# A change to a kernel

A Trainium2 kernel in raw Bass. Each change is traced through the code before it is run; then its result is given, and at the end why.

## The inputs

From the reference program:

~~~python
kernel_name = 'mk_flamingo_gated_d2_seqx_r8_1e4a97'
~~~

The reference program's inputs, by name, type and shape:

~~~text
x: float32 [16, 256, 128]
ctx_1024: float32 [16, 64, 128]
mask_BxS2_if1: int32 [16, 64]
mask_BxS2_ik0: int32 [16, 64]
g_xattn: float32 [2]
g_ffn: float32 [2]
L0_xattn_Wq: float32 [128, 128]
L0_xattn_Wk: float32 [128, 128]
L0_xattn_Wv: float32 [128, 128]
L0_xattn_Wo: float32 [128, 128]
L0_ffn_wqkv: float32 [2, 128, 1536]
L0_ffn_q_scale: float32 [2, 64]
L0_ffn_k_scale: float32 [2, 64]
L0_ffn_wo: float32 [2, 512, 128]
L0_ffn_ln_g: float32 [2, 128]
L0_ffn_ln_b: float32 [2, 128]
L0_ffn_w1: float32 [2, 128, 682]
L0_ffn_b1: float32 [2, 682]
L0_ffn_w2: float32 [2, 341, 128]
L0_ffn_b2: float32 [2, 128]
L1_xattn_Wq: float32 [128, 128]
L1_xattn_bq: float32 [128]
L1_xattn_Wk: float32 [128, 128]
L1_xattn_bk: float32 [128]
L1_xattn_Wv: float32 [128, 128]
L1_xattn_bv: float32 [128]
L1_xattn_Wfc: float32 [128, 128]
L1_xattn_bfc: float32 [128]
L1_ffn_router_w: float32 [8, 128]
L1_ffn_w1: float32 [128, 1536]
L1_ffn_w2: float32 [1536, 128]
~~~

## The kernel

This version passes the check below. Parts that the changes do not touch are left out, as marked.

~~~python
from contextlib import ExitStack
import numpy as np
import concourse.bass as bass
from concourse import mybir
F32 = mybir.dt.float32
F32R = mybir.dt.float32r
BF16 = mybir.dt.bfloat16
I32 = mybir.dt.int32
U32 = mybir.dt.uint32
ALU = mybir.AluOpType
ACT = mybir.ActivationFunctionType
AX_X = mybir.AxisListType.X
P = 128
D = 128
B, S, SC = 16, 256, 64
T = B * S // P
UPS = S // P
XH, XD = 16, 8
XP = XH // 2
HALF = D // 2
LH, LD, WIN = 8, 64, 64
LP = LH // 2
INNER = LH * LD
QK_SCALE = 8
HID = 341
HCH = [128, 128, 85]
EW = [128] * 4 + [256] * 4
E = len(EW)
CH = sum(EW) // P
UNROLL = 4
AWAY = -2.0e38
LOCAL_AWAY = -1.0e24
PADDED = -1.0e38
def position_tables():
# ... lines 35 to 40 left out
    base = (half + f(0.4 * LD)) / f(1.4 * LD)
    power = (t - f(S // 2)) / f(WIN // 2)
    sc = np.power(base[None, :], power[:, None])
    sc = np.concatenate([sc, sc], -1).astype(f)
    cos, sin = np.cos(fr).astype(f), np.sin(fr).astype(f)
    sgn = np.concatenate([-np.ones(LD // 2, f), np.ones(LD // 2, f)])
    c = np.stack([cos * sc * f(QK_SCALE), cos / sc], 1)
    s = np.stack([sin * sc * sgn * f(QK_SCALE), sin / sc * sgn], 1)
    lay = lambda a: a.reshape(UPS, P, 2, LD).transpose(1, 0, 2, 3).reshape(P, -1).astype(f)
    return lay(c), lay(s)
def constants():
    f = np.float32
    p = np.arange(P)
    cos, sin = position_tables()
    own = (p[:, None] % HALF // XD == np.arange(XH // 2)[None, :]).astype(f)
    tri = np.zeros((P, P), f)
    tri[HALF, :] = 1
    tri[HALF + 1:, 0:WIN - 1] = np.eye(WIN - 1)
    k = np.arange(SC)
    causal = np.zeros((P, SC), f)
    causal[HALF + 1:] = np.where(k[None, :] > k[:SC - 1, None], AWAY, 0)
    half = (p[:, None] // SC == np.arange(2)[None, :]).astype(f)
    iota = np.broadcast_to(np.arange(E, dtype=f), (P, E))
    own_pad = own.copy()
    own_pad[HALF] = 1
    c32 = np.concatenate([np.eye(P, dtype=f), own, own_pad, half, iota, cos, sin, tri, causal], 1)
    x, q = p // WIN, p % WIN
    m = np.zeros((P, UPS, 2, WIN), f)
    k = np.arange(WIN)
    for u in range(UPS):
        for w in (2 * u, 2 * u + 1):
            for slot, kw in enumerate(local_keys(w)):
                rel = None if kw is None else k[None, :] + (kw - w) * WIN - q[:, None]
                bad = np.ones((P, WIN), bool) if rel is None else (rel > 0) | (rel < -WIN)
                m[:, u, slot] = np.where((x == w % 2)[:, None], np.where(bad, LOCAL_AWAY, 0), m[:, u, slot])
    c16 = np.concatenate([np.eye(P, dtype=f), m.reshape(P, -1)], 1)
    return np.ascontiguousarray(c32), np.ascontiguousarray(c16.astype(f))
def local_keys(w):
    return (w, w - 1 if w else None) if w % 2 == 0 else (w - 1, w)
def after(eng, sem, count):
    if count > 0:
        eng.wait_ge(sem, count)
def settle(eng, totals):
    for sem, count in totals:
        eng.wait_ge(sem, count)
class Shared:
    def __init__(self, nc, a, out, ctx):
        self.nc, self.a, self.out, self.ctx = nc, a, out, ctx
        def sb(name, cols, dt=F32, rows=P):
            return ctx.enter_context(nc.sbuf_tensor(name, [rows, cols], dt))
        self.x, self.y = sb("x", T * D), sb("y", T * D)
        self.c32 = sb("c32", a["c32"].shape[1])
        self.c16 = sb("c16", a["c16"].shape[1], BF16)
        c32, c16 = self.c32, self.c16
# ... lines 95 to 100 left out
        self.iota = c32[:, o:o + E]
        o += E
        self.cos_t, self.sin_t = c32[:, o:o + nt], c32[:, o + nt:o + 2 * nt]
        o += 2 * nt
        self.tri, self.causal = c32[:, o:o + P], c32[:, o + P:o + P + SC]
        self.ident16 = c16[:, 0:P]
        self.lmask = c16[:, P:].rearrange("p (u n) -> p u n", u=UPS)
        self.small = sb("small", 64)
        small = self.small
        self.neg_half, self.one = small[:, 0:1], small[:, 1:2]
        self.tg, self.graw = small[:, 2:6], small[:, 6:10]
        self.bq, self.bk, self.bvc = small[:, 10:12], small[:, 12:14], small[:, 14:15]
        self.wq = [sb(f"wq{l}", 2 * D) for l in range(2)]
# ... lines 114 to 126 left out
        self.s_aw, self.s_mw, self.s_ew = (ctx.enter_context(nc.semaphore(i)) for i in ("aw", "mw", "ew"))
        self.n_aw, self.n_mw = 16 * 8, 16 * 13
    def sem(self, name):
        return self.ctx.enter_context(self.nc.semaphore(name))
def tok(t, n):
    return t[:, D * n:D * n + D]
def col(v):
    return v.rearrange("(p o) -> p o", o=1)
def load_twice(eng, dst, src, signal):
    for e in range(2):
        eng.dma_start(dst.rearrange("p (i e c) -> p i e c", i=2, e=2)[:, :, e, :], src.rearrange("p (i c) -> p i c", i=2))\
            .then_inc(signal, 16)
def load_bias_twice(eng, dst, src, signal):
    for e in range(2):
        for i in range(2):
            eng.dma_start(dst[HALF * e:HALF * e + HALF, i:i + 1], col(src[HALF * i:HALF * i + HALF])).then_inc(signal, 16)
class Phase:
    def __init__(self, g, name):
        self.g, self.name = g, name
        self.mem, self.taken = ExitStack(), [{}, {}]
    def sb(self, label, cols, dt=F32, rows=P):
        return self.mem.enter_context(self.g.nc.sbuf_tensor(f"{self.name}_{label}", [rows, cols], dt))
    def many(self, label, n, cols, dt=F32):
        return [self.sb(f"{label}{i}", cols, dt) for i in range(n)]
    def bank(self, label, at, n=1):
        with ExitStack() as mem:
            if at:
                mem.enter_context(self.g.nc.psum_tensor(f"{self.name}_{label}_below", [P, 512 * at], F32))
            return mem.enter_context(self.g.nc.psum_tensor(f"{self.name}_{label}", [P, 512 * n], F32))
    def take(self, pe, l, label):
        for sem, count in self.taken[l][label]:
            pe.wait_ge(sem, count)
    def close(self):
        self.mem.close()
def load_attention_weights(eng, g, l, part):
    a, (i, j) = g.a, divmod(part - 2, 3)
    if part == 0:
        src, dst = a["L0_ffn_wqkv"][l], g.wqkv[:, :]
    elif part == 1:
        src, dst = a["L0_ffn_wo"][l].rearrange("(c p) d -> p c d", p=P), g.lwo[:, :].rearrange("p (c d) -> p c d", d=D)
    else:
        v, lo = a[("L0_ffn_q_scale", "L0_ffn_k_scale")[i]][l], (LD * i, 2 * LD + LD * i, 2 * LD + LD * i + LD // 2)[j]
        of = (slice(0, LD), slice(LD // 2, LD), slice(0, LD // 2))[j]
        src, dst = v[of].partition_broadcast(P), g.scl[:, lo:lo + of.stop - of.start]
    eng.dma_start(dst, src).then_inc(g.s_aw, 16)
def load_mlp_weights(sp, g, l):
    a, bias = g.a, g.a["L0_ffn_b1"][l]
    sp.dma_start(g.mw1[:, :], a["L0_ffn_w1"][l]).then_inc(g.s_mw, 16)
    sp.dma_start(g.vec[:, 0:1], col(a["L0_ffn_ln_g"][l])).then_inc(g.s_mw, 16)
    sp.dma_start(g.vec[:, 1:2], col(a["L0_ffn_ln_b"][l])).then_inc(g.s_mw, 16)
    for c, k in enumerate(HCH):
        sp.dma_start(g.mw2[0:k, D * c:D * c + D], a["L0_ffn_w2"][l][P * c:P * c + k, :]).then_inc(g.s_mw, 16)
        sp.dma_start(g.vec[0:k, 2 + c:3 + c], col(bias[P * c:P * c + k])).then_inc(g.s_mw, 16)
        sp.dma_start(g.vec[0:k, 5 + c:6 + c], col(bias[HID + P * c:HID + P * c + k])).then_inc(g.s_mw, 16)
    sp.dma_start(g.mw2[HCH[2]:HCH[2] + 1, 2 * D:3 * D], a["L0_ffn_b2"][l].rearrange("(o d) -> o d", o=1)).then_inc(g.s_mw, 16)
def load_expert_weights(sp, g):
    a = g.a
    sp.dma_start(g.w1[:, :], a["L1_ffn_w1"]).then_inc(g.s_ew, 16)
    sp.dma_start(g.rw[:, :], a["router_wT"]).then_inc(g.s_ew, 16)
    sp.dma_start(g.w2[:, :].rearrange("p (c d) -> p c d", d=D), a["L1_ffn_w2"].rearrange("(c p) d -> p c d", p=P))\
        .then_inc(g.s_ew, 16)
class Norm:
    def __init__(self, g, name):
        self.g = g
        self.s_st, self.s_rs, self.s_nm = (g.sem(f"{name}_{i}") for i in ("stats", "rstd", "norm"))
    def stats(self, v, k, t, src):
        after(v, self.s_nm, k - 1)
        v.bn_stats(t[:, 0:6], src).then_inc(self.s_st, 1)
        v.wait_ge(self.s_st, 2 * k + 1)
        v.bn_aggr(t[:, 6:8], t[:, 0:6]).then_inc(self.s_st, 1)
    def rstd(self, g, k, t):
        g.wait_ge(self.s_st, 2 * k + 2)
        after(g, self.s_nm, k - 1)
        g.tensor_scalar(t[:, 8:9], t[:, 7:8], 1e-5, None, ALU.add).then_inc(self.s_rs, 1)
        g.wait_ge(self.s_rs, 2 * k + 1)
        g.tensor_tensor(t[:, 9:10], t[:, 8:9], self.g.neg_half, ALU.pow).then_inc(self.s_rs, 1)
    def norm(self, v, k, t, dst, src):
        v.wait_ge(self.s_rs, 2 * k + 2)
        v.tensor_scalar(dst, src, t[:, 6:7], t[:, 9:10], ALU.subtract, ALU.mult).then_inc(self.s_nm, 1)
class Setup(Phase):
# ... lines 207 to 221 left out
        self.ps_a, self.ps_b, self.ps_c = self.bank("ps_a", 0, 2), self.bank("ps_b", 2, 2), self.bank("ps_c", 6, 2)
# ... lines 223 to 225 left out
    def totals(self):
        return [(self.s_key, 48), (self.s_val, 16), (self.s_id, 16), (self.s_tri, 16), (self.s_row0, 16), (self.s_row1, 16),
                (self.s_mc, 32), (self.s_g, 32), (self.s_val1, 16), (self.s_key1, 32), (self.s_bk, 80), (self.s_bq, 64), (self.s_rest, 32),
                (self.s_clear, 2), (self.s_tanh, 1), (self.s_c16, 1), (self.s_k, 4), (self.s_ks, 4), (self.s_kl, 4), (self.s_md, 4),
                (self.s_mk, 2), (self.s_km0, 2), (self.s_mr, 1), (self.s_vp, 4), (self.s_ve, 4), (self.s_vq, 4), (self.s_v1, 4)]
    def load_x(self, sp, i):
        lo, hi = self.x_parts[i:i + 2]
        sp.dma_start(self.g.x[:, D * lo:D * hi].rearrange("p (t d) -> p t d", d=D),
                     self.g.a["x"].rearrange("b (u p) d -> p (b u) d", p=P)[:, lo:hi, :]).then_inc(self.s_x[i], 16)
# ... lines 235 to 263 left out
    def product_k(self, pe, l, i):
        for j in range(2):
            at = slice(512 * j, 512 * j + 512)
            m = pe.matmul(self.ps_k[l][i][:, at], self.g.wk[l][:, P * i:P * i + P], self.ctxT[:, at], start=True, stop=True)
        m.then_inc(self.s_k, 1)
    def product_v(self, pe, l, q, ps):
        for i in range(4):
            b = 4 * q + i
            for lo, at, n in ((0, SC * b - SC, P),) if b else ((0, SC * (B - 1), SC), (SC, 0, SC)):
                m = pe.matmul(ps[lo:lo + n, D * i:D * i + D], self.ctxT[:, at:at + n], self.wv[l][:, :], start=True, stop=True)
        return m
# ... lines 275 to 297 left out
    def loads(self, act):
        g, a = self.g, self.g.a
        load_twice(act, g.wk[0][:, :], a["L0_xattn_WkT"], self.s_key)
        act.dma_start(self.wv[0][:, :], a["L0_xattn_WvT"]).then_inc(self.s_val, 16)
        load_twice(act, g.wq[0][:, :], a["L0_xattn_WqT"], self.s_wq[0])
    def copy_k(self, act, l, i):
        act.wait_ge(self.s_k, 2 * l + i + 1)
        act.activation(self.g.kT[l][:, B * SC * i:B * SC * i + B * SC], self.ps_k[l][i][:, :], ACT.Identity,
                       bias=self.g.bk[:, i:i + 1] if l else 0.0).then_inc(self.s_ks, 1)
        if not l:
            act.activation(self.g.kTm[0:HALF, B * SC * i:B * SC * i + B * SC], self.ps_k[l][i][0:HALF, :], ACT.Copy)\
                .then_inc(self.s_km0, 1)
    def scalar(self, act, l, s):
# ... lines 311 to 314 left out
        if s in (3, 4):
            for q in (2 * s - 6, 2 * s - 5):
                act.wait_ge(self.s_vq, q + 1)
                act.activation(g.vall[1][:, 512 * q:512 * q + 512], self.ps_v1[q], ACT.Copy).then_inc(self.s_v1, 1)
        if s == 2:
            act.wait_ge(self.s_bk, 80)
            for i in range(2):
                self.copy_k(act, 1, i)
        if s == 5:
            act.wait_ge(self.s_g, 32)
            act.activation(g.tg, g.graw, ACT.Tanh).then_inc(self.s_tanh, 1)
    def small_parts(self, v, l, i):
        v.wait_ge(self.s_ks, 2 * l + i + 1)
        low, src = self.g.kT[l][HALF:P, B * SC * i:B * SC * i + B * SC], self.ps_k[l][i][HALF:P, :]
        if l:
            v.scalar_tensor_tensor(out=low, in0=src, scalar=self.g.bk[HALF:P, i:i + 1], in1=low, op0=ALU.add, op1=ALU.subtract)\
                .then_inc(self.s_kl, 1)
        else:
            v.tensor_tensor(low, src, low, ALU.subtract).then_inc(self.s_kl, 1)
    def masked_v(self, v, q):
        g = self.g
        v.wait_ge(self.s_vp, q + 1)
        v.tensor_tensor(g.vall[0][:, 512 * q:512 * q + 512].rearrange("p (b d) -> p b d", d=D),
                        self.ps_v0[q].rearrange("p (b d) -> p b d", d=D),
                        self.maskw[:, 4 * q:4 * q + 4].unsqueeze(2).broadcast_to([P, 4, D]), ALU.mult).then_inc(self.s_ve, 1)
    def vector(self, v, l, s):
        g = self.g
        if s == -3:
            v.wait_ge(self.s_row0, 16)
            self.pad_row(v, 0)
            v.wait_ge(self.s_mc, 32)
            v.tensor_scalar(g.maskc[:, :], self.maskci[:, :], 0.0, None, ALU.not_equal).then_inc(self.s_md, 1)
            for rows, to, at in ((slice(SC, P), slice(0, B), slice(0, B)), (slice(0, SC), slice(1, B), slice(0, B - 1)),
                                 (slice(0, SC), slice(0, 1), slice(B - 1, B))):
                v.tensor_scalar(self.maskw[rows, to], self.maskci[rows, at], 0.0, None, ALU.not_equal).then_inc(self.s_md, 1)
        if s == 0:
            for i in range(2):
# ... lines 352 to 364 left out
    def pad_row(self, v, l):
        row = slice(HALF, HALF + 1)
        for i in range(2):
            v.tensor_scalar(self.g.kTm[row, B * SC * i:B * SC * i + B * SC], self.g.mask1[row, :] if l else self.maski[0][row, :], 0.0,
                            -1e10 * XD ** 0.5 if l else PADDED, ALU.is_equal, ALU.mult).then_inc(self.s_mk, 1)
# ... lines 370 to 375 left out
        c, wait = divmod(s - 2 * T - 8, 3)
# ... lines 377 to 390 left out
LAG = 8
class Cross(Phase):
# ... lines 393 to 405 left out
        self.on, self.onT = self.many("on", 2, D), self.many("onT", 2, D)
        self.st, self.stat = self.many("st", 4, 32), self.many("stat", 2, 2 * XH)
# ... lines 408 to 411 left out
    def rooted(self, l, n):
        return 3 * ((T + LAG) * l + n + 1)
    def sync(self, sp, l, s):
        if s == 0 and not l:
            for part in range(8):
                load_attention_weights(sp, self.g, 0, part)
            load_mlp_weights(sp, self.g, 0)
    def tensor(self, pe, l, s):
        g = self.g
        ps_s, ps_t, ps_x, ps_q, ps_o, ps_w = self.banks[l]
# ... lines 422 to 571 left out
        ps_s, _, _, ps_q, ps_o, ps_w = self.banks[l]
# ... lines 573 to 666 left out
    def gpsimd(self, p, l, s):
# ... lines 668 to 709 left out
        if 0 <= n < T:
# ... lines 711 to 729 left out
            p.wait_ge(self.s_kb, k + 1)
def load_shifted(sp, h, s_d, src, n, k):
    r = n % UNROLL
    sp.dma_start(h[r][:, 0:64], src[:, D * n:D * n + 64]).then_inc(s_d[r], 16)
    sp.dma_start(h[r][1:P, 64:D], src[0:P - 1, D * n + 64:D * n + D]).then_inc(s_d[r], 16)
    if n % 2:
        sp.dma_start(h[r][0:1, 64:D], src[P - 1:P, D * n - 64:D * n]).then_inc(s_d[r], 16)
def landed(k):
    return (48 if k % 2 else 32) * (k // UNROLL + 1)
class Local(Phase):
    def __init__(self, g):
        super().__init__(g, "a")
        self.mem = g.ctx
        self.s_tab, self.s_z, self.s_h, self.s_hc, self.s_vc, self.s_t, self.s_kc, self.s_s, self.s_en, self.s_et, self.s_o, \
            self.s_oc, self.s_y, self.s_yc, self.s_qk, self.s_v, self.s_sq, self.s_r, self.s_ss, self.s_n, self.s_hr, \
            self.s_wh, self.s_wr, self.s_nq, self.s_qc, self.s_mx, self.s_e, self.s_ec = (g.sem(f"a_{i}") for i in (
                "tab", "z", "h", "hc", "vc", "t", "kc", "s", "en", "et", "o", "oc", "y", "yc", "qk", "v", "sq", "r", "ss", "n",
                "hr", "wh", "wr", "nq", "qc", "mx", "e", "ec"))
        self.s_d, self.s_vx = [g.sem(f"a_d{i}") for i in range(UNROLL)], [g.sem(f"a_vx{i}") for i in range(2)]
        nt = UPS * 2 * LD
        self.rtab = self.sb("rtab", 2 * nt)
        self.h = self.many("h", UNROLL, D)
        self.hT, self.hTr = self.many("hT", UNROLL, D, F32R), self.many("hTr", UNROLL, D, F32R)
        self.wqh, self.wqr = self.sb("wqh", 3 * INNER, F32R), self.sb("wqr", 3 * INNER, F32R)
        self.sq = self.sb("sq", 2 * INNER)
        self.rot, self.rot2 = self.many("rot", 2, 2 * INNER), self.sb("rot2", 2 * INNER)
        self.stat = self.many("stat", UNROLL, 64)
# ... lines 757 to 760 left out
    def late(self):
        self.mem = ExitStack()
        self.qT = self.many("qT", 2, LP * P)
        self.kTr = self.many("kTr", 2, LP * S)
        self.vt, self.vx = self.many("vt", UNROLL, INNER), self.many("vx", 2, INNER)
        self.e, self.eT = self.many("e", 2, LP * 2 * P), self.many("eT", 2, LP * 2 * P)
        self.oT = self.many("oT", 2, INNER)
    def sync(self, sp, l, s):
# ... lines 769 to 771 left out
        if 0 <= n < T:
            k = T * l + n
            if l:
                sp.wait_ge(self.mlp.s_yc, n + 1)
            else:
                sp.wait_ge(self.cross.s_yn, n + 1)
            after(sp, self.s_h, k - UNROLL + 1)
            load_shifted(sp, self.h, self.s_d, self.g.y, n, k)
        if s == 16 and l:
            sp.wait_ge(self.mlp.s_y, T)
            sp.wait_ge(self.mlp.s_ac, 3 * T)
            load_mlp_weights(sp, self.g, 1)
        if s == 20 and l:
            load_expert_weights(sp, self.g)
    def project_h(self, pe, dst, n, lo):
        h, hr = self.hT[n % UNROLL], self.hTr[n % UNROLL]
        pe.matmul(dst, h[:, :], self.wqh[:, lo:lo + 512], start=True, stop=False)
        pe.matmul(dst, h[:, :], self.wqr[:, lo:lo + 512], start=False, stop=False)
        return pe.matmul(dst, hr[:, :], self.wqh[:, lo:lo + 512], start=False, stop=True)
    def scores(self, pe, ps_s, pair, e, x, u, b):
        rows, at = slice(LD * e, LD * e + LD), P * (LP * e + pair)
        ky = self.kTr[b % 2][rows, S * pair:S * pair + S].rearrange("p (w k) -> p w k", k=WIN)
        own, other = local_keys(2 * u + x)
        if other is None:
            ky = ky[:, own:own + 1, :].broadcast_to([LD, 2, WIN])
        elif other < own:
            ky = ky[:, other:own + 1, :][:, ::-1, :]
        else:
            ky = ky[:, own:other + 1, :]
        dst = ps_s[WIN * x:WIN * x + WIN, at:at + P].rearrange("p (w k) -> p w k", k=WIN)
        return pe.matmul(dst, self.qT[u][rows, P * pair + WIN * x:P * pair + WIN * x + WIN], ky, start=False, stop=(pair == LP - 1))
    def tensor(self, pe, l, s):
        g = self.g
        ps_qk, ps_t, ps_a, ps_b, ps_s = self.banks[l]
        end = T * l + T
        if s == 0:
            if not l:
                settle(pe, self.setup.totals())
            pe.wait_ge(self.s_wh, l + 1)
            pe.wait_ge(self.s_wr, l + 1)
        n = s - 4
        if 0 <= n < T:
# ... lines 814 to 816 left out
            if n == 0:
                self.take(pe, l, "b")
            self.project_h(pe, ps_b[:, :], n, 1024).then_inc(self.s_v, 1)
        n = s - 7
        if 0 <= n < T:
            k = T * l + n
            pe.wait_ge(self.s_oc, k + 1)
            after(pe, self.s_yc, k)
            pe.wait_ge(self.s_hc, min(k + 7, end))
            pe.wait_ge(self.s_hr, min(k + 7, end))
            for pair in range(LP):
                m = pe.matmul(ps_a[:, 0:D], self.oT[n % 2][:, P * pair:P * pair + P], g.lwo[:, D * pair:D * pair + D],
# ... lines 829 to 831 left out
        if 0 <= n < T:
            k, u, b = T * l + n, n % 2, n // 2
            pe.wait_ge(self.s_qc, k + 1)
            pe.wait_ge(self.s_kc, k + 1)
            after(pe, self.s_e, 8 * k)
            if n == 0:
                self.take(pe, l, "s")
            for e in range(2):
                pe.matmul(ps_s[:, 512 * e:512 * e + 512], g.ident16, g.lmask[:, u, :].unsqueeze(1).broadcast_to([P, LP, P]),
                          start=True, stop=False)
            for pair in range(LP):
                for e in range(2):
                    for x in range(2):
                        m = self.scores(pe, ps_s, pair, e, x, u, b)
            m.then_inc(self.s_s, 1)
        n = s - 1
        if 0 <= n < T:
# ... lines 849 to 853 left out
            if n == 0:
                self.take(pe, l, "qk")
            self.project_h(pe, ps_qk[:, 0:INNER], n, 0).then_inc(self.s_qk, 1)
        n = s - 3
        if 0 <= n < T:
            k = T * l + n
            pe.wait_ge(self.s_n, 4 * k + 4)
            pe.wait_ge(self.s_nq, k + 1)
            after(pe, self.s_ec, k - 2)
            after(pe, self.s_qc, k)
            after(pe, self.s_kc, k)
            if n == 0:
                self.take(pe, l, "t")
# ... lines 867 to 870 left out
        if 0 <= n < T:
            k = T * l + n
            pe.wait_ge(self.s_d[n % UNROLL], landed(k))
            after(pe, self.s_hc, k)
            after(pe, self.s_hr, k)
# ... lines 876 to 878 left out
            pe.transpose(ps_a[:, 0:P], self.h[n % UNROLL][:, :], g.ident).then_inc(self.s_h, 1)
        n = s - 6
        if 0 <= n < T:
            k, u, b = T * l + n, n % 2, n // 2
            pe.wait_ge(self.s_ec, k + 1)
            if u:
                pe.wait_ge(self.s_vx[0], k // 2 + 1)
                pe.wait_ge(self.s_vx[1], k // 2 + 1)
            pe.wait_ge(self.s_vc, min(k + 3, end))
            for pair in range(LP):
                for x in range(2):
                    vv = self.vx[b % 2] if 2 * u + x == 2 else self.vt[n % UNROLL]
                    for e in range(2):
                        at = P * (LP * e + pair) + WIN * x
                        m = pe.matmul(ps_b[LD * e:LD * e + LD, P * pair + WIN * x:P * pair + WIN * x + WIN],
                                      vv[:, P * pair + LD * e:P * pair + LD * e + LD],
                                      self.eT[u][:, at:at + WIN], start=True, stop=True)
            m.then_inc(self.s_o, 1)
        n = s - 5
        if 0 <= n < T:
            k = T * l + n
            pe.wait_ge(self.s_en, k + 1)
            pe.wait_ge(self.s_qc, min(k + 3, end))
            pe.wait_ge(self.s_kc, min(k + 3, end))
            for i in range(2 * LP):
                m = pe.transpose(ps_t[:, P * i:P * i + P], self.e[n % 2][:, P * i:P * i + P], g.ident)
            m.then_inc(self.s_et, 1)
        n = s - 1
        if 0 <= n < T:
            k = T * l + n
            after(pe, self.s_sq, 2 * k)
            after(pe, self.s_r, 4 * k)
            self.project_h(pe, ps_qk[:, INNER:], n, INNER).then_inc(self.s_qk, 1)
    def scalar(self, act, l, s):
        g = self.g
        ps_qk, ps_t, ps_a, ps_b, ps_s = self.banks[l]
        if s == -3:
            if not l:
                settle(act, self.setup.totals())
            act.wait_ge(g.s_aw, g.n_aw * (l + 1))
            act.activation(self.wqh[:, :], g.wqkv[:, :], ACT.Copy).then_inc(self.s_wh, 1)
        n = s - 4
        if 0 <= n < T:
            k, u, b = T * l + n, n % 2, n // 2
            rows = slice(0, WIN) if u else slice(WIN, P)
            act.wait_ge(self.s_v, k + 1)
            after(act, self.s_o, k - 2)
            act.activation(self.vx[b % 2][rows, :], ps_b[rows, :], ACT.Copy).then_inc(self.s_vx[u], 1)
            act.activation(self.vt[n % UNROLL][:, :], ps_b[:, :], ACT.Copy).then_inc(self.s_vc, 1)
        n = s - 1
        if 0 <= n < T:
            k = T * l + n
            act.wait_ge(self.s_qk, 2 * k + 1)
            after(act, self.s_ss, k)
            act.activation(self.sq[:, 0:INNER], ps_qk[:, 0:INNER], ACT.Square).then_inc(self.s_sq, 1)
        n = s - 3
        if 0 <= n < T:
            k, u, b = T * l + n, n % 2, n // 2
            act.wait_ge(self.s_t, k + 1)
            after(act, self.s_s, k - 2)
            act.activation(self.kTr[b % 2][:, :].rearrange("p (r t) -> p r t", t=S)[:, :, P * u:P * u + P],
                           ps_t[:, 512:1024].rearrange("p (r t) -> p r t", t=P), ACT.Copy).then_inc(self.s_kc, 1)
        n = s
        if 0 <= n < T:
            k = T * l + n
            act.wait_ge(self.s_h, k + 1)
            after(act, self.s_v, k - UNROLL + 1)
            act.activation(self.hT[n % UNROLL][:, :], ps_a[:, 0:P], ACT.Copy).then_inc(self.s_hc, 1)
        n = s - 4
        if 0 <= n < T:
            k, stat = T * l + n, self.stat[n % UNROLL]
            act.wait_ge(self.s_mx, 3 * k + 2)
            after(act, self.s_et, k - 1)
            for i in range(2 * LP):
                e, pair = divmod(i, LP)
                root = 48 + 2 * pair + e
                act.activation(self.e[n % 2][:, P * i:P * i + P], ps_s[:, P * i:P * i + P], ACT.Exp, bias=stat[:, 24 + i:25 + i],
                               scale=stat[:, root:root + 1], accum_out=stat[:, 8 + i:9 + i]).then_inc(self.s_e, 1)
        n = s - 1
        if 0 <= n < T:
            k = T * l + n
            act.wait_ge(self.s_qk, 2 * k + 2)
            after(act, self.s_ss, k)
            act.activation(self.sq[:, INNER:], ps_qk[:, INNER:], ACT.Square).then_inc(self.s_sq, 1)
        n = s - 5
        if 0 <= n < T:
            k = T * l + n
            act.wait_ge(self.s_et, k + 1)
            after(act, self.s_o, k - 1)
            act.activation(self.eT[n % 2][:, :], ps_t[:, :], ACT.Copy).then_inc(self.s_ec, 1)
    def rotate(self, v, ps_qk, n, k, i):
        nt, at, u = UPS * 2 * LD, slice(INNER * i, INNER * i + INNER), n % 2
        qk, out1, out2 = (t[:, at].rearrange("p (h d) -> p h d", d=LD) for t in (ps_qk, self.rot[u], self.rot2))
        lo = 2 * LD * u + LD * i
        cos_, sin_ = self.rtab[:, lo:lo + LD], self.rtab[:, nt + lo:nt + lo + LD]
        v.tensor_tensor(out1, qk, cos_.unsqueeze(1).broadcast_to([P, LH, LD]), ALU.mult).then_inc(self.s_r, 1)
        swapped = qk.rearrange("p h (o d) -> p h o d", o=2)[:, :, ::-1, :]
        v.tensor_tensor(out2.rearrange("p h (o d) -> p h o d", o=2), swapped,
                        sin_.rearrange("p (o d) -> p o d", o=2).unsqueeze(1).broadcast_to([P, LH, 2, LD // 2]), ALU.mult)\
            .then_inc(self.s_r, 1)
    def vector(self, v, l, s):
        g = self.g
        ps_qk, ps_t, ps_a, ps_b, ps_s = self.banks[l]
# ... lines 982 to 992 left out
        if s == -2:
            v.wait_ge(self.s_wh, l + 1)
            v.tensor_tensor(self.wqr[:, :], g.wqkv[:, :], self.wqh[:, :], ALU.subtract).then_inc(self.s_wr, 1)
        n = s - 5
        if 0 <= n < T:
            k, stat = T * l + n, self.stat[n % UNROLL]
            v.wait_ge(self.s_e, 8 * k + 8)
            v.reciprocal(stat[:, 16:24], stat[:, 8:16]).then_inc(self.s_mx, 1)
        n = s - 7
        if 0 <= n < T:
            v.wait_ge(self.s_y, T * l + n + 1)
            v.tensor_tensor(tok(g.y, n), ps_a[:, 0:D], tok(g.y, n), ALU.add).then_inc(self.s_yc, 1)
        n = s - 2
        if 0 <= n < T:
            k = T * l + n
            v.wait_ge(self.s_sq, 2 * k + 2)
            after(v, self.s_n, 4 * (k - 4) + 2)
            v.reduce_sum(self.stat[n % UNROLL][:, 32:48], self.sq[:, :].rearrange("p (h d) -> p h d", d=LD), axis=AX_X)\
                .then_inc(self.s_ss, 1)
        n = s - 4
        if 0 <= n < T:
            k, stat = T * l + n, self.stat[n % UNROLL]
            v.wait_ge(self.s_s, k + 1)
            after(v, self.s_en, k - 3)
            v.tensor_reduce(stat[:, 0:8], ps_s[:, :].rearrange("p (r k) -> p r k", k=P), AX_X, ALU.max, negate=True)\
                .then_inc(self.s_mx, 1)
            v.wait_ge(self.s_mx, 3 * k + 1)
            v.wait_ge(self.s_n, 4 * k + 2)
            v.tensor_tensor(stat[:, 24:32].rearrange("p (e r) -> p e r", e=2), stat[:, 0:8].rearrange("p (e r) -> p e r", e=2),
                            stat[:, 48:56].rearrange("p (r e) -> p e r", e=2), ALU.mult).then_inc(self.s_mx, 1)
        n = s - 3
        if 0 <= n < T:
            k = T * l + n
            v.wait_ge(self.s_t, k + 1)
            after(v, self.s_s, k - 1)
            v.tensor_copy(self.qT[n % 2][:, :], ps_t[:, 0:512]).then_inc(self.s_qc, 1)
        n = s - 2
        if 0 <= n < T:
            k = T * l + n
            v.wait_ge(self.s_sq, 2 * k + 2)
            after(v, self.s_t, k - 1)
            after(v, self.s_n, 4 * (k - 1) + 3)
            self.rotate(v, ps_qk, n, k, 1)
        n = s - 6
        if 0 <= n < T:
            k = T * l + n
            v.wait_ge(self.s_o, k + 1)
            after(v, self.s_y, k - 1)
            v.tensor_copy(self.oT[n % 2][:, :], ps_b[:, :]).then_inc(self.s_oc, 1)
        n = s
        if 0 <= n < T:
# ... lines 1044 to 1048 left out
        if 0 <= n < T:
            k = T * l + n
            v.wait_ge(self.s_sq, 2 * k + 1)
            after(v, self.s_t, k - 1)
            after(v, self.s_nq, k)
            self.rotate(v, ps_qk, n, k, 0)
        n = s - 1
        if 0 <= n < T:
            k, r = T * l + n, self.rot[n % 2][:, 0:INNER]
            v.wait_ge(self.s_r, 4 * k + 2)
            v.tensor_tensor(r, r, self.rot2[:, 0:INNER], ALU.add).then_inc(self.s_nq, 1)
    def clear(self, p):
        for t in self.h[::UPS]:
            p.memset(t[0:1, 64:D], 0.0).then_inc(self.s_z, 1)
        p.wait_ge(self.s_z, 2)
    def gpsimd(self, p, l, s):
        g = self.g
        if s == -3 and not l:
            settle(p, self.setup.totals())
            self.clear(p)
            self.mlp.clear(p)
        n = s - 5
        if 0 <= n < T:
            k = T * l + n
            p.wait_ge(self.s_mx, 3 * k + 3)
            e3 = self.e[n % 2][:, :].rearrange("p (r k) -> p r k", k=P)
            p.tensor_tensor(e3, e3, self.stat[n % UNROLL][:, 16:24].unsqueeze(2).broadcast_to([P, 8, P]), ALU.mult)\
                .then_inc(self.s_en, 1)
        n = s - 2
        if 0 <= n < T:
            k, t = T * l + n, self.stat[n % UNROLL]
            r = self.rot[n % 2][:, INNER:]
            p.wait_ge(self.s_ss, k + 1)
            p.tensor_scalar(t[:, 32:48], t[:, 32:48], 1e-24, None, ALU.max).then_inc(self.s_n, 1)
            p.wait_ge(self.s_n, 4 * k + 1)
            after(p, self.s_e, 8 * (k - 3))
            p.tensor_tensor(t[:, 48:64], t[:, 32:48], g.neg_half.broadcast_to([P, 16]), ALU.pow).then_inc(self.s_n, 1)
            p.wait_ge(self.s_r, 4 * k + 4)
            p.tensor_tensor(r, r, self.rot2[:, INNER:], ALU.add).then_inc(self.s_n, 1)
        n = s - 2
        if 0 <= n < T:
            k, t = T * l + n, self.stat[n % UNROLL]
            p.wait_ge(self.s_n, 4 * k + 3)
            r = self.rot[n % 2][:, INNER:].rearrange("p (h d) -> p h d", d=LD)
            p.tensor_tensor(r, r, t[:, 56:64].unsqueeze(2).broadcast_to([P, LH, LD]), ALU.mult).then_inc(self.s_n, 1)
class Mlp(Phase):
    def __init__(self, g):
        super().__init__(g, "f")
        self.mem = g.ctx
        self.s_z, self.s_t, self.s_hc, self.s_g, self.s_a, self.s_y, self.s_yc, self.s_gl, self.s_ac, self.s_up = (
            g.sem(f"f_{i}") for i in ("z", "t", "hc", "g", "a", "y", "yc", "gl", "ac", "up"))
        self.s_d = [g.sem(f"f_d{i}") for i in range(UNROLL)]
# ... lines 1101 to 1108 left out
    def sync(self, sp, l, s):
        if s == 0 and not l:
            sp.wait_ge(self.s_z, 2)
        n = s
        if 0 <= n < T:
            k = T * l + n
            sp.wait_ge(self.local.s_yc, k + 1)
            after(sp, self.ln.s_nm, k - UNROLL + 1)
            load_shifted(sp, self.h, self.s_d, self.g.y, n, k)
# ... lines 1118 to 1228 left out
    def clear(self, p):
        for t in self.h[::UPS]:
            p.memset(t[0:1, 64:D], 0.0).then_inc(self.s_z, 1)
        p.wait_ge(self.s_z, 2)
        for t in self.act:
            p.memset(t[64:P, 2 * P:3 * P], 1.0).then_inc(self.s_z, 1)
        p.wait_ge(self.s_z, 4)
    def gpsimd(self, p, l, s):
        n = s - 2
        if 0 <= n < T:
            self.ln.rstd(p, T * l + n, self.st[n % 2])
        if l and 13 <= s < 17:
            self.experts.low(p, s - 13)
class Experts(Phase):
# ... lines 1243 to 1253 left out
        self.probs, self.ri = self.sb("rt", 8 * 64), self.many("ri", 2, E, U32)
        own = self.sb("up", CH * 512)
        self.up = [[(g.y if c < 8 else g.vall[0])[:, 512 * (c % 8):512 * (c % 8) + 512] for c in range(CH)],
                   [own[:, 512 * c:512 * c + 512] for c in range(CH)]]
# ... lines 1258 to 1261 left out
    def results(self, n):
        return self.ps_z if n > T - 4 and n % 2 else self.ps_y
    def rt(self, n):
        return self.probs[:, 64 * (n % 8):64 * (n % 8) + 64]
    def sync(self, sp, l, s):
        g = self.g
        n = s - 8
        if 0 <= n < T:
            sp.wait_ge(self.s_up, n + 1)
            sp.dma_start(g.out.rearrange("b s d -> (b s) d")[P * n:P * n + P, :], tok(g.x, n)).then_inc(self.s_out, 16)
        if n == T - 1:
            sp.wait_ge(self.s_out, 16 * T)
    def rounded(self, act, i):
        at = slice(CH * P // 4 * i, CH * P // 4 * i + CH * P // 4)
        if i == 0:
            act.wait_ge(self.g.s_ew, 48)
        act.activation(self.w1h[:, at], self.g.w1[:, at], ACT.Copy).then_inc(self.s_wh, 1)
    def low(self, p, i):
        at = slice(CH * P // 4 * i, CH * P // 4 * i + CH * P // 4)
        p.wait_ge(self.s_wh, i + 1)
        p.tensor_tensor(self.w1l[:, at], self.g.w1[:, at], self.w1h[:, at], ALU.subtract).then_inc(self.s_wl, 1)
# ... lines 1283 to 1365 left out
        rt, t, ti = self.rt(n), self.rt(i), self.ri[i % 2]
# ... lines 1367 to 1411 left out
    def gpsimd(self, p, l, s):
# ... lines 1413 to 1417 left out
        if 0 <= n < T:
# ... lines 1419 to 1425 left out
            p.wait_ge(self.s_comb, 4 * n + 3)
            p.tensor_tensor(t[:, 40:48], t[:, 24:32], t[:, 32:40], ALU.add).then_inc(self.s_comb, 1)
def build(nc, a, out):
    with ExitStack() as ctx:
# ... lines 1430 to 1434 left out
        local, mlp = Local(g), Mlp(g)
# ... lines 1436 to 1440 left out
        cross.mlp, local.cross, local.mlp, mlp.local, mlp.experts, experts.cross = mlp, cross, mlp, local, experts, cross
        cross.taken[0] = {"x": [], "q": [], "s": [(setup.s_ve, 4)], "t": [(setup.s_v1, 2)],
                          "o": [(setup.s_v1, 3)], "w": [(setup.s_v1, 4)]}
        local.taken[0] = {"a": [(cross.s_hc, T)], "qk": [(cross.s_sm, 2 * T)], "t": [(cross.s_tc, T)],
                          "b": [(cross.s_qc, T), (cross.s_qr, T)],
                          "s": [(cross.s_oc, T), (cross.s_on, 2 * T), (cross.s_nc, T), (cross.s_up, T)]}
        for l in range(2):
            k = T * (l + 1)
            mlp.taken[l] = {"x": [(local.s_sq, 2 * k), (local.s_r, 4 * k)], "g": [(local.s_e, 8 * k)],
                            "a": [(local.s_ec, k), (local.s_qc, k), (local.s_kc, k)],
                            "y": [(local.s_yc, k), (local.s_oc, k), (local.s_vc, k)] + [(s, k // 2) for s in local.s_vx]}
        local.taken[1] = {"qk": [(mlp.s_gl, 3 * T)], "a": [(mlp.s_hc, T)], "b": [(mlp.s_hc, T)], "t": [(mlp.s_ac, 3 * T)],
                          "s": [(mlp.s_yc, T)]}
        cross.taken[1] = {"x": [(mlp.s_hc, 2 * T)], "q": [(mlp.s_hc, 2 * T)], "s": [(mlp.s_gl, 6 * T)], "t": [(mlp.s_ac, 6 * T)],
                          "o": [(mlp.s_yc, 2 * T)], "w": [(mlp.s_yc, 2 * T)]}
        experts.taken[0] = {"x": [(cross.s_hc, 2 * T)], "r": [(cross.s_qc, 2 * T), (cross.s_qr, 2 * T)],
                            "h": [(cross.s_sm, 4 * T), (cross.s_oc, 2 * T), (cross.s_on, 4 * T)], "y": [(cross.s_tc, 2 * T)]}
# ... lines 1458 to 1463 left out
        def turn(step):
            live = [x for x in stages if x[2] - 15 <= step]
            for j in (0, 3, 5):
                if stages[j + 2][2] - 3 <= step < stages[j + 2][2] + 8:
                    return live
            return reversed(stages)
        block = ctx.enter_context(nc.Block())
        @block.sync
        def _(sp):
            for step in steps:
                for stage, l, start in turn(step):
                    stage.sync(sp, l, step - start)
        @block.tensor
        def _(pe):
            for step in steps:
                for stage, l, start in turn(step):
                    stage.tensor(pe, l, step - start)
        @block.scalar
        def _(act):
            setup.loads(act)
            for step in steps:
                for stage, l, start in turn(step):
                    stage.scalar(act, l, step - start)
        @block.vector
        def _(v):
            for step in steps:
                for stage, l, start in turn(step):
                    stage.vector(v, l, step - start)
        @block.gpsimd
        def _(p):
            for step in steps:
                for stage, l, start in turn(step):
                    stage.gpsimd(p, l, step - start)
_AS_IS = ["x", "mask_BxS2_if1", "mask_BxS2_ik0", "g_xattn", "g_ffn", "L0_ffn_wqkv", "L0_ffn_q_scale", "L0_ffn_k_scale",
          "L0_ffn_wo", "L0_ffn_ln_g", "L0_ffn_ln_b", "L0_ffn_w1", "L0_ffn_b1", "L0_ffn_w2", "L0_ffn_b2", "L1_xattn_bq",
          "L1_xattn_bk", "L1_xattn_bv", "L1_xattn_bfc", "L1_ffn_w1", "L1_ffn_w2"]
_TRANSPOSED = {"L0_xattn_WqT": "L0_xattn_Wq", "L0_xattn_WkT": "L0_xattn_Wk", "L0_xattn_WvT": "L0_xattn_Wv",
               "L0_xattn_WoT": "L0_xattn_Wo", "L1_xattn_WqT": "L1_xattn_Wq", "L1_xattn_WkT": "L1_xattn_Wk",
               "L1_xattn_WvT": "L1_xattn_Wv", "L1_xattn_WfcT": "L1_xattn_Wfc", "router_wT": "L1_ffn_router_w"}
def kernel(**inputs):
# ... lines 1504 to 1512 left out
    for name, v in arrays.items():
        key = f"in_{name}_dram"
        sent[key] = v
        args[name] = nc.dram_tensor(key, v.shape, mybir.dt.from_np(v.dtype), kind="ExternalInput").ap()
    out = nc.dram_tensor("out_0_dram", (B, S, D), F32, kind="ExternalOutput").ap()
# ... lines 1518 to 1521 left out
~~~

## The check

Each version is built for the chip and then run in the instruction-level simulator with its race detector on. The run must end, and the outputs must be finite and agree with the reference within bounds. A version can fail by a data race, a semaphore race, a deadlock, NaN or inf, wrong values, a read of memory that it has not written, or a refusal by the build. The simulator fills memory that was never written with NaN and refuses most reads of bytes that still belong to an earlier tile.

## Change 1, to the kernel above

~~~diff
--- before.py
+++ after.py
@@ -22,6 +22,8 @@
 LP = LH // 2
 INNER = LH * LD
 QK_SCALE = 8
+ROOT_SHIFT = 16
+NORM_CAP = 2.0 ** 48
 HID = 341
 HCH = [128, 128, 85]
 EW = [128] * 4 + [256] * 4
@@ -44,8 +46,9 @@
     sc = np.concatenate([sc, sc], -1).astype(f)
     cos, sin = np.cos(fr).astype(f), np.sin(fr).astype(f)
     sgn = np.concatenate([-np.ones(LD // 2, f), np.ones(LD // 2, f)])
-    c = np.stack([cos * sc * f(QK_SCALE), cos / sc], 1)
-    s = np.stack([sin * sc * sgn * f(QK_SCALE), sin / sc * sgn], 1)
+    up = f(2.0 ** (ROOT_SHIFT // 2))
+    c = np.stack([cos * sc * f(QK_SCALE), cos / sc], 1) * up
+    s = np.stack([sin * sc * sgn * f(QK_SCALE), sin / sc * sgn], 1) * up
     lay = lambda a: a.reshape(UPS, P, 2, LD).transpose(1, 0, 2, 3).reshape(P, -1).astype(f)
     return lay(c), lay(s)
 def constants():
@@ -64,15 +67,15 @@
     own_pad = own.copy()
     own_pad[HALF] = 1
     c32 = np.concatenate([np.eye(P, dtype=f), own, own_pad, half, iota, cos, sin, tri, causal], 1)
-    x, q = p // WIN, p % WIN
-    m = np.zeros((P, UPS, 2, WIN), f)
+    q = p % WIN
+    m = np.zeros((P, UPS, 2, 2, WIN), f)
     k = np.arange(WIN)
     for u in range(UPS):
         for w in (2 * u, 2 * u + 1):
             for slot, kw in enumerate(local_keys(w)):
                 rel = None if kw is None else k[None, :] + (kw - w) * WIN - q[:, None]
                 bad = np.ones((P, WIN), bool) if rel is None else (rel > 0) | (rel < -WIN)
-                m[:, u, slot] = np.where((x == w % 2)[:, None], np.where(bad, LOCAL_AWAY, 0), m[:, u, slot])
+                m[:, u, w % 2, slot] = np.where(bad, LOCAL_AWAY, 0)
     c16 = np.concatenate([np.eye(P, dtype=f), m.reshape(P, -1)], 1)
     return np.ascontiguousarray(c32), np.ascontiguousarray(c16.astype(f))
 def local_keys(w):
@@ -104,7 +107,7 @@
         o += 2 * nt
         self.tri, self.causal = c32[:, o:o + P], c32[:, o + P:o + P + SC]
         self.ident16 = c16[:, 0:P]
-        self.lmask = c16[:, P:].rearrange("p (u n) -> p u n", u=UPS)
+        self.lmask = c16[:, P:].rearrange("p (u x n) -> p u x n", u=UPS, x=2)
         self.small = sb("small", 64)
         small = self.small
         self.neg_half, self.one = small[:, 0:1], small[:, 1:2]
@@ -323,6 +326,7 @@
         if s == 5:
             act.wait_ge(self.s_g, 32)
             act.activation(g.tg, g.graw, ACT.Tanh).then_inc(self.s_tanh, 1)
+            act.preload_act_table_set("natural_log_exp_and_others")
     def small_parts(self, v, l, i):
         v.wait_ge(self.s_ks, 2 * l + i + 1)
         low, src = self.g.kT[l][HALF:P, B * SC * i:B * SC * i + B * SC], self.ps_k[l][i][HALF:P, :]
@@ -742,9 +746,9 @@
         self.mem = g.ctx
         self.s_tab, self.s_z, self.s_h, self.s_hc, self.s_vc, self.s_t, self.s_kc, self.s_s, self.s_en, self.s_et, self.s_o, \
             self.s_oc, self.s_y, self.s_yc, self.s_qk, self.s_v, self.s_sq, self.s_r, self.s_ss, self.s_n, self.s_hr, \
-            self.s_wh, self.s_wr, self.s_nq, self.s_qc, self.s_mx, self.s_e, self.s_ec = (g.sem(f"a_{i}") for i in (
+            self.s_wh, self.s_wr, self.s_nq, self.s_qc, self.s_mx, self.s_e, self.s_ec, self.s_rt = (g.sem(f"a_{i}") for i in (
                 "tab", "z", "h", "hc", "vc", "t", "kc", "s", "en", "et", "o", "oc", "y", "yc", "qk", "v", "sq", "r", "ss", "n",
-                "hr", "wh", "wr", "nq", "qc", "mx", "e", "ec"))
+                "hr", "wh", "wr", "nq", "qc", "mx", "e", "ec", "rt"))
         self.s_d, self.s_vx = [g.sem(f"a_d{i}") for i in range(UNROLL)], [g.sem(f"a_vx{i}") for i in range(2)]
         nt = UPS * 2 * LD
         self.rtab = self.sb("rtab", 2 * nt)
@@ -777,6 +781,13 @@
                 sp.wait_ge(self.cross.s_yn, n + 1)
             after(sp, self.s_h, k - UNROLL + 1)
             load_shifted(sp, self.h, self.s_d, self.g.y, n, k)
+        n = s - 4
+        if 0 <= n < T:
+            k, u, b = T * l + n, n % 2, n // 2
+            rows = slice(0, WIN) if u else slice(WIN, P)
+            sp.wait_ge(self.s_vc, k + 1)
+            after(sp, self.s_o, k - 2 - u)
+            sp.dma_start(self.vx[b % 2][rows, :], self.vt[n % UNROLL][rows, :]).then_inc(self.s_vx[u], 16)
         if s == 16 and l:
             sp.wait_ge(self.mlp.s_y, T)
             sp.wait_ge(self.mlp.s_ac, 3 * T)
@@ -837,8 +848,10 @@
             if n == 0:
                 self.take(pe, l, "s")
             for e in range(2):
-                pe.matmul(ps_s[:, 512 * e:512 * e + 512], g.ident16, g.lmask[:, u, :].unsqueeze(1).broadcast_to([P, LP, P]),
-                          start=True, stop=False)
+                for x in range(2):
+                    quarter = slice(LD * e, LD * e + LD)
+                    pe.matmul(ps_s[WIN * x:WIN * x + WIN, 512 * e:512 * e + 512], g.ident16[quarter, quarter],
+                              g.lmask[quarter, u, x, :].unsqueeze(1).broadcast_to([LD, LP, P]), start=True, stop=False)
             for pair in range(LP):
                 for e in range(2):
                     for x in range(2):
@@ -857,7 +870,7 @@
         n = s - 3
         if 0 <= n < T:
             k = T * l + n
-            pe.wait_ge(self.s_n, 4 * k + 4)
+            pe.wait_ge(self.s_n, 2 * k + 2)
             pe.wait_ge(self.s_nq, k + 1)
             after(pe, self.s_ec, k - 2)
             after(pe, self.s_qc, k)
@@ -882,8 +895,8 @@
             k, u, b = T * l + n, n % 2, n // 2
             pe.wait_ge(self.s_ec, k + 1)
             if u:
-                pe.wait_ge(self.s_vx[0], k // 2 + 1)
-                pe.wait_ge(self.s_vx[1], k // 2 + 1)
+                pe.wait_ge(self.s_vx[0], 16 * (k // 2 + 1))
+                pe.wait_ge(self.s_vx[1], 16 * (k // 2 + 1))
             pe.wait_ge(self.s_vc, min(k + 3, end))
             for pair in range(LP):
                 for x in range(2):
@@ -919,18 +932,28 @@
             act.activation(self.wqh[:, :], g.wqkv[:, :], ACT.Copy).then_inc(self.s_wh, 1)
         n = s - 4
         if 0 <= n < T:
-            k, u, b = T * l + n, n % 2, n // 2
-            rows = slice(0, WIN) if u else slice(WIN, P)
+            k = T * l + n
             act.wait_ge(self.s_v, k + 1)
             after(act, self.s_o, k - 2)
-            act.activation(self.vx[b % 2][rows, :], ps_b[rows, :], ACT.Copy).then_inc(self.s_vx[u], 1)
             act.activation(self.vt[n % UNROLL][:, :], ps_b[:, :], ACT.Copy).then_inc(self.s_vc, 1)
+        n = s - 2
+        if 0 <= n < T:
+            k, t = T * l + n, self.stat[n % UNROLL]
+            if l and n == 0:
+                act.preload_act_table_set("natural_log_exp_and_others")
+            act.wait_ge(self.s_ss, 2 * k + 2)
+            act.activation(t[:, 32:48], t[:, 32:48], ACT.Ln, scale=2.0 ** ROOT_SHIFT).then_inc(self.s_rt, 1)
         n = s - 1
         if 0 <= n < T:
             k = T * l + n
             act.wait_ge(self.s_qk, 2 * k + 1)
-            after(act, self.s_ss, k)
+            after(act, self.s_ss, 2 * k - 1)
             act.activation(self.sq[:, 0:INNER], ps_qk[:, 0:INNER], ACT.Square).then_inc(self.s_sq, 1)
+        n = s - 2
+        if 0 <= n < T:
+            k, t = T * l + n, self.stat[n % UNROLL]
+            act.wait_ge(self.s_rt, 2 * k + 1)
+            act.activation(t[:, 48:64], t[:, 32:48], ACT.Exp, scale=-0.5).then_inc(self.s_rt, 1)
         n = s - 3
         if 0 <= n < T:
             k, u, b = T * l + n, n % 2, n // 2
@@ -958,7 +981,7 @@
         if 0 <= n < T:
             k = T * l + n
             act.wait_ge(self.s_qk, 2 * k + 2)
-            after(act, self.s_ss, k)
+            after(act, self.s_ss, 2 * k - 1)
             act.activation(self.sq[:, INNER:], ps_qk[:, INNER:], ACT.Square).then_inc(self.s_sq, 1)
         n = s - 5
         if 0 <= n < T:
@@ -1006,9 +1029,11 @@
         if 0 <= n < T:
             k = T * l + n
             v.wait_ge(self.s_sq, 2 * k + 2)
-            after(v, self.s_n, 4 * (k - 4) + 2)
-            v.reduce_sum(self.stat[n % UNROLL][:, 32:48], self.sq[:, :].rearrange("p (h d) -> p h d", d=LD), axis=AX_X)\
-                .then_inc(self.s_ss, 1)
+            after(v, self.s_rt, 2 * (k - 4) + 2)
+            norms = self.stat[n % UNROLL][:, 32:48]
+            v.reduce_sum(norms, self.sq[:, :].rearrange("p (h d) -> p h d", d=LD), axis=AX_X).then_inc(self.s_ss, 1)
+            v.wait_ge(self.s_ss, 2 * k + 1)
+            v.tensor_scalar(norms, norms, 1e-24, NORM_CAP, ALU.max, ALU.min).then_inc(self.s_ss, 1)
         n = s - 4
         if 0 <= n < T:
             k, stat = T * l + n, self.stat[n % UNROLL]
@@ -1017,7 +1042,7 @@
             v.tensor_reduce(stat[:, 0:8], ps_s[:, :].rearrange("p (r k) -> p r k", k=P), AX_X, ALU.max, negate=True)\
                 .then_inc(self.s_mx, 1)
             v.wait_ge(self.s_mx, 3 * k + 1)
-            v.wait_ge(self.s_n, 4 * k + 2)
+            v.wait_ge(self.s_rt, 2 * k + 2)
             v.tensor_tensor(stat[:, 24:32].rearrange("p (e r) -> p e r", e=2), stat[:, 0:8].rearrange("p (e r) -> p e r", e=2),
                             stat[:, 48:56].rearrange("p (r e) -> p e r", e=2), ALU.mult).then_inc(self.s_mx, 1)
         n = s - 3
@@ -1031,7 +1056,7 @@
             k = T * l + n
             v.wait_ge(self.s_sq, 2 * k + 2)
             after(v, self.s_t, k - 1)
-            after(v, self.s_n, 4 * (k - 1) + 3)
+            after(v, self.s_n, 2 * (k - 1) + 1)
             self.rotate(v, ps_qk, n, k, 1)
         n = s - 6
         if 0 <= n < T:
@@ -1052,11 +1077,6 @@
             after(v, self.s_t, k - 1)
             after(v, self.s_nq, k)
             self.rotate(v, ps_qk, n, k, 0)
-        n = s - 1
-        if 0 <= n < T:
-            k, r = T * l + n, self.rot[n % 2][:, 0:INNER]
-            v.wait_ge(self.s_r, 4 * k + 2)
-            v.tensor_tensor(r, r, self.rot2[:, 0:INNER], ALU.add).then_inc(self.s_nq, 1)
     def clear(self, p):
         for t in self.h[::UPS]:
             p.memset(t[0:1, 64:D], 0.0).then_inc(self.s_z, 1)
@@ -1067,6 +1087,11 @@
             settle(p, self.setup.totals())
             self.clear(p)
             self.mlp.clear(p)
+        n = s - 2
+        if 0 <= n < T:
+            k, r = T * l + n, self.rot[n % 2][:, 0:INNER]
+            p.wait_ge(self.s_r, 4 * k + 2)
+            p.tensor_tensor(r, r, self.rot2[:, 0:INNER], ALU.add).then_inc(self.s_nq, 1)
         n = s - 5
         if 0 <= n < T:
             k = T * l + n
@@ -1076,19 +1101,14 @@
                 .then_inc(self.s_en, 1)
         n = s - 2
         if 0 <= n < T:
-            k, t = T * l + n, self.stat[n % UNROLL]
-            r = self.rot[n % 2][:, INNER:]
-            p.wait_ge(self.s_ss, k + 1)
-            p.tensor_scalar(t[:, 32:48], t[:, 32:48], 1e-24, None, ALU.max).then_inc(self.s_n, 1)
-            p.wait_ge(self.s_n, 4 * k + 1)
-            after(p, self.s_e, 8 * (k - 3))
-            p.tensor_tensor(t[:, 48:64], t[:, 32:48], g.neg_half.broadcast_to([P, 16]), ALU.pow).then_inc(self.s_n, 1)
+            k, r = T * l + n, self.rot[n % 2][:, INNER:]
             p.wait_ge(self.s_r, 4 * k + 4)
             p.tensor_tensor(r, r, self.rot2[:, INNER:], ALU.add).then_inc(self.s_n, 1)
         n = s - 2
         if 0 <= n < T:
             k, t = T * l + n, self.stat[n % UNROLL]
-            p.wait_ge(self.s_n, 4 * k + 3)
+            p.wait_ge(self.s_n, 2 * k + 1)
+            p.wait_ge(self.s_rt, 2 * k + 2)
             r = self.rot[n % 2][:, INNER:].rearrange("p (h d) -> p h d", d=LD)
             p.tensor_tensor(r, r, t[:, 56:64].unsqueeze(2).broadcast_to([P, LH, LD]), ALU.mult).then_inc(self.s_n, 1)
 class Mlp(Phase):
@@ -1448,7 +1468,7 @@
             k = T * (l + 1)
             mlp.taken[l] = {"x": [(local.s_sq, 2 * k), (local.s_r, 4 * k)], "g": [(local.s_e, 8 * k)],
                             "a": [(local.s_ec, k), (local.s_qc, k), (local.s_kc, k)],
-                            "y": [(local.s_yc, k), (local.s_oc, k), (local.s_vc, k)] + [(s, k // 2) for s in local.s_vx]}
+                            "y": [(local.s_yc, k), (local.s_oc, k), (local.s_vc, k)]}
         local.taken[1] = {"qk": [(mlp.s_gl, 3 * T)], "a": [(mlp.s_hc, T)], "b": [(mlp.s_hc, T)], "t": [(mlp.s_ac, 3 * T)],
                           "s": [(mlp.s_yc, T)]}
         cross.taken[1] = {"x": [(mlp.s_hc, 2 * T)], "q": [(mlp.s_hc, 2 * T)], "s": [(mlp.s_gl, 6 * T)], "t": [(mlp.s_ac, 6 * T)],
~~~

### Trace

1. The hunks, in order.
- Constants: `ROOT_SHIFT = 16`, `NORM_CAP = 2.0 ** 48`; both rotary tables are multiplied by 2^8.
- Mask: `m` becomes (P, UPS, 2, 2, WIN); `g.lmask` becomes a (u, x, n) view and c16 widens.
- `preload_act_table_set` after Tanh; a new semaphore `s_rt`.
- SP: a new DMA from `vt[n % 4]` to half of `vx[b % 2]`, on `s_vx[u]`, by 16.
- PE: mask matmuls become 64x64 quarters into `ps_s`; the `s_n` and `s_vx` counts change.
- ScalarE: the vx copy goes; Ln and Exp on `stat` are added; the `s_ss` waits are rescaled.
- VectorE: the clamp joins the reduction (`s_ss` by 2 per tile); the q addition leaves.
- GpSimd: takes the q addition, drops the clamp and pow; `s_n` falls to 2 per tile.
- Build: `mlp.taken["y"]` drops `s_vx`.

2. Scaling. Ln of 2^16·n, then Exp with -0.5, gives n^-0.5 / 256. Both q and k after `rotate` are 256 times larger, while `sq` still squares the unscaled `ps_qk`. For k, the multiplication by `t[:, 56:64]` restores the old value. For q, the scores grow by 256, and `scale=stat[:, root:root + 1]` together with the bias product divide by 256. The clamp gives a Ln argument from about 6.6e-20 to 2^64, positive and finite. The mask of -1e24, times the smallest root 2^-24/256, is still about -2e14. No value fault here.

3. Mask matmuls. For e = 1, x = 0 the stationary operand is `ident16[64:128, 64:128]`, and the moving rows 64..127 hold the mask of x = 0 at q = p % 64. The product lands on output partitions 0..63, bank 1 of `ps_s`. The moving operand is [64, 4, 128], that is 512 columns, one bank. Could `start=True` for x = 1 erase x = 0? The Trainium skill's PSUM page says the clear covers the bank times the written quadrants: x = 0 has quadrants 0 and 1, x = 1 has 2 and 3. Row tile e = 0 writes bank 0 and e = 1 bank 1, for the mask and the scores alike, so row tiles do not meet in a bank.

4. `stat` columns 32:48. For tile 5 the reduction waits `s_rt >= 2*(5-4)+2 = 4`, which is both Ln and Exp of tile 1, the previous owner of slot 1. It raises `s_ss` to 11; the clamp waits 11 and raises 12; Ln waits 12; Exp waits `s_rt >= 11`. Columns 48:64 of tile 1 are read by GpSimd, VectorE and ScalarE. GpSimd's read precedes `s_n >= 4`, the PE transpose, `s_t` and ScalarE's kTr copy; VectorE's read precedes `s_mx >= 5`, which ScalarE waited on. ScalarE's own reads reach `s_et` through normalization and transposition. Exp of tile 5 follows these.
The removed GpSimd `s_e` guard is thereby covered.

5. `sq` reuse: the Square for tile k waits `s_ss >= 2k - 1`, the reduction of tile k - 1; at k = 16 that is 31. This is the right increment, because the clamp does not read `sq`.

6. `s_n` and `s_nq`. GpSimd adds q in step k + 2 after `s_r >= 4k + 2`. `rotate(..., 0)` of tile k + 1 waits `s_nq >= k + 1`, raised in that same step before GpSimd meets any wait on this rotation. Addition and multiplication of k give 2k + 1 and 2k + 2. PE waits 2k + 2, and `rotate(..., 1)` waits 2(k - 1) + 1. Counts agree.

7. Does Ln ahead of the Square close a cycle? In step s, Ln needs the reduction of tile s - 2. VectorE needs both Squares of that tile, issued in step s - 1, and before it the reciprocal of s - 5 and the y product of s - 7, which PE issues before its waits on the later work of step s. Exp then needs the q projection of s - 1, preceded on PE by scores whose inputs belong to step s - 1. No cycle shows. The first line of that projection's waits is left out.

8. The new DMA, buffer side. Tile 4 (u = 0, b = 2) writes rows 64..127 of `vx[0]`; its last reader is tile 1, and `after(sp, self.s_o, 2)` covers it. Tile 5 writes rows 0..63 and waits `s_o >= 2`: the same reader. At k = 16, `s_o >= 14` covers tile 13, the last reader of `vx[0]`. `vt[0]` of tile 4 is rewritten by tile 8 after `s_o >= 6`, so tile 5's products are finished, and these waited for the DMA of tile 4. For tile 5, the rewrite at tile 9 needs `s_o >= 7`, which is beyond tile 5. If each `s_vx` wait means what it says, both buffers are ordered.

9. The new DMA, semaphore side. Can a second DMA on `s_vx[u]` be in flight before the first is waited for? Take u = 1, tiles 1 and 3, both on `s_vx[1]`.
- The DMA of tile 1 needs `s_vc >= 2`.
- The DMA of tile 3 needs `s_vc >= 4` and `after(sp, self.s_o, 3 - 2 - 1)`, which is no wait.
- The first to wait for tile 1's DMA is `pe.wait_ge(self.s_vx[1], 16)` in the products of tile 1, step 7.
- `s_vc = 4` needs the v projection of tile 3, which PE issues in step 7 before those products. ScalarE's copy waits `s_o >= 1`, tile 0, and an even tile waits on neither `s_vx`.
So nothing shown makes tile 3's DMA wait for tile 1's completion.

10. Middle trip: k = 7 and k = 9. DMA 9 waits `s_vc >= 10` and `s_o >= 6`, tile 5. Tile 5's products wait `s_vx[1] >= 48`, the DMAs of tiles 1, 3, 5. Tile 7's DMA needs the fourth 16. Tile 7's products wait 64 with DMA 9 free to post on the same semaphore. For u = 0, tiles 6 and 8: DMA 8 waits `s_o >= 6`, while DMA 6 is awaited only by tile 7's products. The same overlap arises. The PE wait `s_vc >= min(k + 3, end)` even makes tile k + 2's copy finish before tile k's products go.

11. Does issuing both from SP order them? The Trainium skill's DMA page says completion is not FIFO per issuing engine, and that with two DMAs in flight on one semaphore a wait can pass on a mixture of increments; it asks for one semaphore per in-flight slot. `load_shifted`, by contrast, uses four `s_d` and reissues only after `s_h`, which follows the wait on `s_d`. The wait of 16·(k//2 + 1) is thus one that increments of DMA k + 2 can help to meet. If it passes early, the vx read also loses its order, but the semaphore fault comes first.

12. Remaining places. Dropping `s_vx` from `mlp.taken` follows from ScalarE no longer reading `ps_b` for vx; `s_vc` covers the PSUM read. c16 grows by 512 bytes per partition; its staging lines are left out. Whether the preload call is accepted depends on a builder not printed; Ln and Exp are in the set it names.

13. Weighing. Values, buffers and counts close. The unclosed point is `s_vx`: two unordered DMAs per semaphore with a wait between their totals, present on nearly every tile by structure. In simulated time the earlier one has probably landed, so a checker that looks only at actual overlap might stay silent. A checker of orderings would report a semaphore race, and that is the forecast.

Verdict before the run: it fails with a semaphore race (chance of passing: 36 in 100).

### Result

The version failed with a semaphore race.

~~~text
SemaphoreRace: PE (I-2833) waits for semaphore $192 a_vx1 >= 16, which can be met by SP (I-140) (incremented it to 16) and also by SP (I-153) (incremented it to 32): on hardware the wait may pass after either.
~~~

## Trying a fix

Step 9 found it: PE I-2833 is tile 1's wait for a_vx1 >= 16, SP I-140 tile 1's DMA and I-153 tile 3's. Each DMA must start after the earlier one on its semaphore lands. A wait on SP supplies this for both halves without new semaphores.

~~~diff
--- before.py
+++ after.py
@@ -788,4 +788,5 @@
             sp.wait_ge(self.s_vc, k + 1)
             after(sp, self.s_o, k - 2 - u)
+            after(sp, self.s_vx[u], 16 * (k // 2))
             sp.dma_start(self.vx[b % 2][rows, :], self.vt[n % UNROLL][rows, :]).then_inc(self.s_vx[u], 16)
         if s == 16 and l:
~~~

Before tile k, exactly k // 2 DMAs were issued on s_vx[u], so tile 3 now waits 16 and tile 32 waits 256. PE's waits keep their counts, and a later increment follows those counted. The new wait depends only on DMAs already issued, so it closes no cycle. It adds no semaphore and no memory. The remaining risk is a second fault that the race hid, in the mask matmuls, the Ln and Exp roots or left-out lines. Chance of passing: 85 in 100.

The patched version passed the check.

The run confirms that the wait on SP removes the race, and the check found no second fault; the patched version was not run on a chip. The patch cures the fault. It gives up the overlap of tile k's `vx` copy with tile k - 2's and holds SP's later work for it. "Each DMA must start after the earlier one on its semaphore lands" is too strong: starting after PE's wait also serves. A semaphore for each of the four halves of `vx` would serve too: there `after(sp, self.s_o, k - 2 - u)` already puts tile k's DMA after the products that waited for tile k - 4's.

## Why change 1 failed

An increment that a wait did not count is safe if it is ordered after the wait or after the counted increments. The Trainium skill's DMA page gives the chip's reason: early engine completions of a second DMA can fill the count, so PE may read stale `vx` rows. Before the change, a ScalarE activation raised `s_vx[u]` by 1, and ScalarE's strict FIFO queue kept those increments in order.

The trace in hindsight. Step 9 decided it, and steps 10 and 11 carried it to later tiles and to the DMA rule; all three hold. The result settles step 13's doubt that a checker "might stay silent": it reported the possible order. The patched version keeps the Ln and Exp preload, the mask quarters and the `stat` guards, so step 12's open build question about the preload is settled. Step 6 relied on the unprinted offset of `rotate(..., 0)`. Step 7 understates its gap: it says that the first line of the q projection's waits is left out, but lines 849 to 853 are left out there, and apart from `take` no wait of that projection is printed. The patched version restores the `vx` order that step 11 names as lost.

To carry over. When a copy on an in-order engine becomes a DMA, look for a wait that counts an earlier DMA on a semaphore but not a later one, and check that the later one is issued only after the earlier ones have landed or that wait has passed; one wait for the total of several DMAs needs no such order. Otherwise give buffers in rotation a semaphore each, or make the issuing queue wait on the previous DMA or on something that follows that wait.
